# A change to a kernel

A Trainium2 kernel in raw Bass. Each change is traced through the code before it is run; then its result is given, and at the end why.

## The kernel

This version passes the check below. Parts that the changes do not touch are left out, as marked.

~~~python
import concourse.bass as bass
from concourse import mybir
from contextlib import ExitStack
def conv_attn_hybrid_kernel(nc, x, norm_w, norm_b, wq, bq, wk, bk, wv, bv_rows, wo, bo,
                            l1_wqT, l1_bq, l1_wkvT, l1_bkv_rows, router_w, router_b_rows,
                            expert_w, expert_b3, c_ident, c_center, c_mean, c_group, c_sel, c_lower,
                c_edges, out):
    fp32, bf16, fp16, i32 = mybir.dt.float32, mybir.dt.bfloat16, mybir.dt.float16, mybir.dt.int32
    ALU = mybir.AluOpType
    ACT = mybir.ActivationFunctionType
    AX = mybir.AxisListType
    B, C, N = x.shape
    P = 128
    T = 512
    NCH = N // T
    KT = N // P
    NP = KT // 2
    E = router_w.shape[1]
    GPARTS = 3
    NB = N // 256
    GN_EPS = LN_EPS = 1e-5
    TOP = 16384.0
    RSQRT_SEED = float(0x5F3759DF)
    RSQRT_STEPS = 12
    LAG = 3
    PREP_STEPS = 27
    H_STEP = 21
    GATE_STEPS = 15
    ctx = ExitStack()
    with ctx:
        def sb(name, shape, dt=fp32):
            return ctx.enter_context(nc.sbuf_tensor(name, shape, dt))
        def pb(name, shape):
            return ctx.enter_context(nc.psum_tensor(name, shape, fp32))
        def sem(name):
            return ctx.enter_context(nc.semaphore(name))
        ident = sb("ident", [P, P])
# ... lines 38 to 40 left out
        group = sb("group", [P, P])
        ones = sb("ones", [P, P])
# ... lines 43 to 45 left out
        wq_s, wk_s, wv_s, wo_s = (sb(n, [P, P]) for n in ("wq_s", "wk_s", "wv_s", "wo_s"))
        wq1_s = sb("wq1_s", [P, P])
        wkv1_s = sb("wkv1_s", [P, 2 * P])
        cols = sb("cols", [P, 6])
        gw_c, gb_c, bq_c, bk_c, bo_c, bq1_c = (cols[:, i:i + 1] for i in range(6))
        bv_s = sb("bv_s", [P, P])
# ... lines 52 to 56 left out
        xs = sb("xs", [P, N])
        qh, ql, kh, kl = (sb(n, [P, N], fp16) for n in ("qh", "ql", "kh", "kl"))
        vs = sb("vs", [P, KT, P])
        st = sb("st", [P, NP, 2 * T])
        self32 = st[0:E * GPARTS, NP - 1, 0:E * P]
        temps = st[:, :, :].rearrange("p a n -> p (a n)")
        h = temps[:, 0:N]
        qf, kf = temps[:, N:2 * N], temps[:, 2 * N:3 * N]
        qkf = temps[:, N:3 * N].rearrange("p (a n) -> p a n", a=2)
        bstats = sb("bstats", [P, NCH, 6])
        chst = sb("chst", [P, 2])
        gst = sb("gst", [P, 2])
        gsm = sb("gsm", [P, 8])
        amx = sb("amx", [P, 2, NCH])
        am2 = sb("am2", [P, 2])
        amr = sb("amr", [2, 1])
        amd = sb("amd", [2, 2])
        ag = sb("ag", [P, 2])
        iv = sb("iv", [P, 2])
        sc = sb("sc", [P, 1])
        acc = sb("acc", [P, 2, T])
        mx = acc[:, 0, :]
# ... lines 79 to 106 left out
        SB = 3
        psS = pb("psS", [P, SB, T])
        psM = pb("psM", [P, T])
        psO = pb("psO", [P, T])
        ps0 = pb("ps0", [P, T])
        ps1 = pb("ps1", [P, T])
        ps2 = pb("ps2", [P, T])
        consts_loaded, consts_made, x_loaded = sem("consts_loaded"), sem("consts_made"), sem("x_loaded")
        prep_step, group_summed, h_read = sem("prep_step"), sem("group_summed"), sem("h_read")
        q_made, kv_made = sem("q_made"), sem("kv_made")
        q_stored, kv_held, absmax_taken, absmax_turned = (
            sem(n) for n in ("q_stored", "kv_held", "absmax_taken", "absmax_turned"))
        absmax_shared, high_parts, low_parts = sem("absmax_shared"), sem("high_parts"), sem("low_parts")
        scores_ready, scores_copied, max_taken, shifted = (
            sem(n) for n in ("scores_ready", "scores_copied", "max_taken", "shifted"))
        probs_ready, pv_done, rows_added = sem("probs_ready"), sem("pv_done"), sem("rows_added")
# ... lines 123 to 126 left out
        heads_copied, heads_normed, heads_mixed, layer0_out = (
            sem(n) for n in ("heads_copied", "heads_normed", "heads_mixed", "layer0_out"))
# ... lines 129 to 136 left out
        gates_turned, gates_stored, gate_spread, gated, expert_done, result_ready, stored = (
            sem(n) for n in ("gates_turned", "gates_stored", "gate_spread", "gated", "expert_done",
                             "result_ready", "stored"))
        block = ctx.enter_context(nc.Block())
        n_const = [0]
        def walk(eng, prepare, first_scores, chunk, side):
            def image(b, n0, first):
                prepare(b, n0)
                first_scores(b, n0)
                if first:
                    for c in range(NCH - 2):
                        chunk(b, c, c, c % 2, 2)
                else:
                    chunk(b, 0, n0, 0, 2)
                    chunk(b, 1, n0 + 1, 1, 2)
                    with eng.Fori(1, NCH // 2 - 1) as twos:
                        c = twos * 2
                        chunk(b, c, n0 + c, 0, 2)
                        chunk(b, c + 1, n0 + c + 1, 1, 2)
                chunk(b, NCH - 2, n0 + NCH - 2, 0, 1)
                chunk(b, NCH - 1, n0 + NCH - 1, 1, 0)
            image(0, 0, True)
            with eng.Fori(1, B) as b:
                image(b, b * NCH, False)
            for n in range(B * NCH, B * NCH + LAG):
                for j in range(NP):
                    side(n, n % NCH, n % 2, j)
        def has(n, lag):
            return not isinstance(n, int) or lag <= n < B * NCH + lag
        def tile_in_image(c, back):
            return (c - back) % NCH if isinstance(c, int) else c - back
        @block.sync
        def _(sp):
            def const(dst, src):
                sp.dma_start(dst, src).then_inc(consts_loaded, 16)
                n_const[0] += 16
            for i, v in enumerate((norm_w, norm_b, bq, bk, bo, l1_bq)):
                const(cols[:, i:i + 1], v)
            for dst, src in ((group, c_group), (wq_s, wq), (wk_s, wk), (wv_s, wv), (bv_s, bv_rows)):
                const(dst[:, :], src)
            def load_x(b):
                sp.dma_start(xs[:, :], x[bass.ds(b, 1), :, :].rearrange("a c n -> (a c) n")).then_inc(x_loaded, 16)
            def store(m, b, j):
                sp.wait_ge(result_ready, m + 1)
                sp.dma_start(out[bass.ds(b, 1), :, j * T:(j + 1) * T].rearrange("a c n -> (a c) n"),
                             ob[:, :]).then_inc(stored, 16)
            load_x(0)
            for dst, src in ((ident, c_ident), (center, c_center), (wo_s, wo), (lower, c_lower), (wq1_s, l1_wqT),
                             (wkv1_s, l1_wkvT), (bkv1_s, l1_bkv_rows), (rw_s, router_w), (rb_s, router_b_rows),
                             (eb_s, expert_b3), (meancol, c_mean)):
                const(dst[:, :], src)
            const(self32, c_sel)
            const(edges[:, :, :].rearrange("p a n -> p (a n)"), c_edges)
            const(ew_s[:, :, :], expert_w.rearrange("e d c -> d e c"))
            for m in range(NCH - LAG):
                store(m, 0, m)
            with sp.Fori(1, B) as b:
                sp.wait_ge(layer0_out, b * NCH)
                load_x(b)
                for m in range(NCH - LAG, NCH):
                    store((b - 1) * NCH + m, b - 1, m)
                for m in range(NCH - LAG):
                    store(b * NCH + m, b, m)
            for m in range(NCH - LAG, NCH):
                store((B - 1) * NCH + m, B - 1, m)
            sp.wait_ge(stored, 16 * B * NCH)
        CONSTS = n_const[0]
        @block.gpsimd
        def _(pool):
            nc.gpsimd.memset(ones[:, :], 1.0).then_inc(consts_made, 1)
            def ln_diagonal(k, m):
                pool.wait_ge(rsqrt_step[k], RSQRT_STEPS * m + RSQRT_STEPS)
                if not (isinstance(m, int) and m == 0):
                    pool.wait_ge(ln_spread[k], m)
                nc.gpsimd.tensor_tensor(dgn[:, :, :], ident[:, :].unsqueeze(1).to_broadcast([P, 4, P]),
                                        rsm[k][:, 3, :].unsqueeze(2).to_broadcast([P, 4, P]),
                                        ALU.mult).then_inc(ln_diag[k], 1)
# ... lines 214 to 226 left out
            def mask_edges(m):
                pool.wait_ge(l1_kv_stored, 2 * m + 2)
                for s in (0, 1):
                    last = nc.gpsimd.tensor_tensor(v3[:, :, 2 * s, :], v3[:, :, 1, :],
                                                   edges[:, s, :].unsqueeze(2).to_broadcast([P, 4, P]), ALU.mult)
                last.then_inc(edges_masked, 1)
            def side(n, c, par, j):
                if j == 3 and has(n, 1):
                    ln_diagonal(0, n - 1)
                if j == 8 and has(n, 1):
                    mask_edges(n - 1)
                if j == 15 and has(n, 2):
                    ln_diagonal(1, n - 2)
            def chunk(b, c, n, par, ahead):
                for j in range(NP):
                    if j:
                        add_rows(n, j)
                    side(n, c, par, j)
                fold_rows(n)
            pool.wait_ge(consts_loaded, CONSTS)
            walk(pool, lambda b, n0: None, lambda b, n0: None, chunk, side)
        @block.scalar
        def _(act):
            act.wait_ge(consts_loaded, CONSTS)
            nc.scalar.activation(sel[:, :, :].rearrange("p a n -> p (a n)"), self32, ACT.Copy).then_inc(consts_made, 1)
            nc.scalar.activation(identb[:, :], ident[:, :], ACT.Copy).then_inc(consts_made, 1)
            def prepare(b, n0):
                for t in range(NCH):
                    act.wait_ge(q_made, NCH * b + t + 1)
                    nc.scalar.activation(qf[:, t * T:(t + 1) * T], psS[:, t % 2, :], ACT.Identity,
                                         bias=bq_c).then_inc(q_stored, 1)
                act.wait_ge(prep_step, PREP_STEPS * b + PREP_STEPS)
                for dst, src, s in ((kh, kf, 1), (qh, qf, 0)):
                    nc.scalar.activation(dst[:, :], src, ACT.Copy, scale=iv[:, s:s + 1]).then_inc(high_parts, 1)
            def copy_scores(n, k, first):
                act.wait_ge(scores_ready, KT * n + k + 1)
                if not first:
                    act.wait_ge(pv_done, NP * (n - 1) + k // 2 + 1)
                    act.wait_ge(rows_added, NP * (n - 1) + max(k // 2, 1))
                nc.scalar.activation(st[:, k // 2, (k % 2) * T:(k % 2 + 1) * T], psS[:, k % SB, :],
                                     ACT.Copy).then_inc(scores_copied, 1)
            def exponentiate(n, j):
                act.wait_ge(shifted, NP * n + j + 1)
                nc.scalar.activation(st[:, j, :], st[:, j, :], ACT.Exp, scale=sc[:, :]).then_inc(probs_ready, 1)
            def first_scores(b, n0):
                act.wait_ge(low_parts, 2 * b + 2)
                for k in range(KT):
                    copy_scores(n0, k, True)
            def ln_center(k, m):
                act.wait_ge(centered[k], m + 1)
                nc.scalar.activation(xc[:, :], ps0[:, :], ACT.Copy).then_inc(center_copied[k], 1)
                act.wait_ge(center_copied[k], m + 1)
                nc.scalar.activation(sq[:, :], xc[:, :], ACT.Square).then_inc(squared[k], 1)
            def l1_query(m, par):
                act.wait_ge(l1_q_made, m + 1)
                nc.scalar.activation(q1[:, par, :], ps0[:, :], ACT.Identity, bias=bq1_c).then_inc(l1_q_stored, 1)
            def scale_window(m, j, tiles_added):
                act.wait_ge(window_added, 4 * tiles_added)
# ... lines 285 to 295 left out
            def copy_heads(n):
                act.wait_ge(pv_done, NP * n + NP)
                nc.scalar.activation(osb[:, :], psO[:, :], ACT.Copy).then_inc(heads_copied, 1)
            def side(n, c, par, j):
                if has(n, 1):
                    if j == 1:
                        ln_center(0, n - 1)
                    if j == 5:
                        l1_query(n - 1, 1 - par)
                if has(n, 2):
                    if j == 11:
                        scale_window(n - 2, tile_in_image(c, 2), min(n, B * NCH) if isinstance(n, int) else n)
                    if j == 13:
                        ln_center(1, n - 2)
                if has(n, 3):
                    if j == 1:
                        exp_logits(n - 3)
                    if j == 3:
                        store_gates(n - 3)
            def chunk(b, c, n, par, ahead):
                for j in range(3):
                    exponentiate(n, j)
                for j in range(NP):
                    if ahead:
                        copy_scores(n + 1, 2 * j, False)
                        copy_scores(n + 1, 2 * j + 1, False)
                    side(n, c, par, j)
                    if j + 3 < NP:
                        exponentiate(n, j + 3)
                copy_heads(n)
            walk(act, prepare, first_scores, chunk, side)
        @block.vector
        def _(dve):
            v = nc.vector
            dve.wait_ge(consts_loaded, CONSTS)
            def rsqrt(var, s, step, base, k0):
                def link(ins):
                    ins.then_inc(step, 1)
                    link.k += 1
                    dve.wait_ge(step, base + link.k)
                link.k = k0
                link(v.tensor_scalar(s[1].bitcast(i32), s[0].bitcast(i32), 1, None, ALU.logical_shift_right))
# ... lines 338 to 340 left out
                    link(v.scalar_tensor_tensor(s[2], s[1], -0.5, s[0], ALU.mult, ALU.mult))
                    link(v.scalar_tensor_tensor(s[3], s[2], 1.5, s[3], ALU.add, ALU.mult))
                return link.k
            def prepare(b, n0):
                base = PREP_STEPS * b
                k = 0
                def link(ins):
                    nonlocal k
                    ins.then_inc(prep_step, 1)
                    k += 1
                    dve.wait_ge(prep_step, base + k)
                dve.wait_ge(x_loaded, 16 * b + 16)
                for t in range(NCH):
                    last = v.bn_stats(bstats[:, t, :], xs[:, t * T:(t + 1) * T])
                if not isinstance(b, int):
                    dve.wait_ge(window_scaled, n0 - 2)
                link(last)
                v.memset(mst[:, 0:2 * P], 0.0).then_inc(prep_step, 1)
                k += 1
                link(v.bn_aggr(chst[:, :], bstats[:, :, :].rearrange("p a n -> p (a n)")))
                link(v.scalar_tensor_tensor(chst[:, 1:2], chst[:, 0:1], chst[:, 0:1], chst[:, 1:2], ALU.mult, ALU.add))
                dve.wait_ge(group_summed, b + 1)
                link(v.tensor_copy(gst[:, :], ps0[:, 0:2]))
                s = [gsm[:, i:i + 1] for i in range(8)]
                link(v.scalar_tensor_tensor(s[4], gst[:, 0:1], gst[:, 0:1], gst[:, 1:2], ALU.mult, ALU.subtract))
                link(v.tensor_scalar(s[0], s[4], -1.0, GN_EPS, ALU.mult, ALU.add))
                k = rsqrt(None, s, prep_step, base, k)
                link(v.tensor_tensor(s[5], s[3], gw_c, ALU.mult))
                link(v.scalar_tensor_tensor(s[6], gst[:, 0:1], s[5], gb_c, ALU.mult, ALU.subtract))
                if not isinstance(b, int):
                    dve.wait_ge(pv_done, NP * n0)
                    dve.wait_ge(rows_added, NP * n0)
                link(v.tensor_scalar(h, xs[:, :], s[5], s[6], ALU.mult, ALU.subtract))
                for t in range(NCH):
                    i = NCH * b + t
                    tile = slice(t * T, (t + 1) * T)
                    dve.wait_ge(kv_made, i + 1)
                    v.tensor_scalar(kf[:, tile], (psS[:, 2, :], psM[:, :])[t % 2], bk_c, None, ALU.add).then_inc(kv_held, 1)
                    v.tensor_tensor(vs[:, 4 * t:4 * t + 4, :], (ps0, ps1)[t % 2][:, :].rearrange("p (a n) -> p a n", a=4),
                                    bv_s[:, :].unsqueeze(1).to_broadcast([P, 4, P]), ALU.add).then_inc(kv_held, 1)
                    dve.wait_ge(q_stored, i + 1)
                    dve.wait_ge(kv_held, 2 * i + 2)
                    last = v.tensor_reduce(amx[:, :, t:t + 1], qkf[:, :, tile], AX.X, ALU.max,
                                           apply_absolute_value=True)
                link(last)
                v.tensor_reduce(am2[:, :].unsqueeze(2), amx[:, :, :], AX.X, ALU.max).then_inc(absmax_taken, 1)
                dve.wait_ge(absmax_turned, b + 1)
                link(v.tensor_reduce(amr[:, :], ps0[0:2, 0:P], AX.X, ALU.max))
                v.tensor_scalar(amd[:, :], ident[0:2, 0:2], amr[:, :], None, ALU.mult).then_inc(prep_step, 1)
                k += 1
                dve.wait_ge(absmax_shared, b + 1)
                link(v.tensor_scalar(ag[:, :], ps0[:, 0:2], 1e-30, None, ALU.max))
                v.tensor_scalar(sc[:, :], ag[:, 0:1], ag[:, 1:2], float(C) ** -0.5 / TOP ** 2, ALU.mult, ALU.mult)
                link(v.reciprocal(iv[:, :], ag[:, :]))
                v.tensor_scalar(iv[:, :], iv[:, :], TOP, None, ALU.mult).then_inc(prep_step, 1)
                k += 1
                assert k == PREP_STEPS, k
                dve.wait_ge(prep_step, base + PREP_STEPS)
                for i, (lo, hi, src, s) in enumerate(((kl, kh, kf, 1), (ql, qh, qf, 0))):
                    dve.wait_ge(high_parts, 2 * b + i + 1)
                    v.scalar_tensor_tensor(lo[:, :], src, iv[:, s:s + 1], hi[:, :], ALU.mult,
                                           ALU.subtract).then_inc(low_parts, 1)
            def take_max(n, k):
                dve.wait_ge(scores_copied, KT * n + k + 1)
                half = acc[:, k % 2, :]
                if k < 2:
                    v.tensor_copy(half, psS[:, k % SB, :]).then_inc(max_taken, 1)
                else:
                    dve.wait_ge(max_taken, KT * n + k - 1)
                    v.tensor_tensor(half, psS[:, k % SB, :], half, ALU.max).then_inc(max_taken, 1)
            def fold_max(n):
                dve.wait_ge(max_taken, KT * n + KT)
# ... lines 413 to 416 left out
            def query_maxima(n):
                dve.wait_ge(max_turned, n + 1)
                v.tensor_reduce(mq[:, :].unsqueeze(2), ps1[:, :].rearrange("p (a n) -> p a n", a=4), AX.X,
                                ALU.max).then_inc(query_max, 1)
                dve.wait_ge(query_max, n + 1)
                if not (isinstance(n, int) and n == 0):
                    dve.wait_ge(max_spread, n)
                diagonal(dgm, mq[:, :]).then_inc(max_diag, 1)
# ... lines 425 to 435 left out
            def residual(c, n, par):
                dve.wait_ge(heads_mixed, n + 1)
                v.scalar_tensor_tensor(tt[:, par, :], ps1[:, :], bo_c, xs[:, bass.ds(c * T, T)], ALU.add,
                                       ALU.add).then_inc(layer0_out, 1)
            def shift(n, j):
                if j == 0:
                    dve.wait_ge(max_spread, n + 1)
                pair = st[:, j, :].rearrange("p (a n) -> p a n", a=2)
                v.tensor_tensor(pair, pair, psM[:, :].unsqueeze(1).to_broadcast([P, 2, T]),
                                ALU.subtract).then_inc(shifted, 1)
            def first_scores(b, n0):
                for k in range(KT):
                    take_max(n0, k)
                fold_max(n0)
                query_maxima(n0)
# ... lines 451 to 481 left out
                def link(ins):
                    ins.then_inc(gate_step, 1)
                    link.k += 1
                    dve.wait_ge(gate_step, GATE_STEPS * m + link.k)
# ... lines 486 to 518 left out
            def gate_input(m, e):
                dve.wait_ge(gate_spread, E * m + e + 1)
                if e >= 2:
                    dve.wait_ge(expert_done, E * m + e - 1)
                v.tensor_tensor(zg[:, e % 2, :], ps2[:, :], z[:, :], ALU.mult).then_inc(gated, 1)
# ... lines 524 to 528 left out
            def side(n, c, par, j):
                if has(n, 1):
                    if j == 2:
                        ln_rsqrt(0, n - 1)
                    if j == 4:
                        ln_scale(0, n - 1, y)
                    if j in (6, 7):
                        l1_keys_values(n - 1, j - 6)
                    if j in (9, 10):
                        add_windows(n - 1, tile_in_image(c, 1), j - 9)
                if has(n, 3):
                    if j == 0:
                        ln_scale(1, n - 3, z)
                    if j == 1:
                        gate_logits(n - 3)
                    if j == 2:
                        gate_weights(n - 3)
                    if 4 <= j < 4 + E:
                        gate_input(n - 3, j - 4)
                    if j == 12:
                        result(n - 3)
                if has(n, 2):
                    if j == 12:
                        l1_residual(n - 2, par)
                    if j == 14:
                        ln_rsqrt(1, n - 2)
            def chunk(b, c, n, par, ahead):
                for j in range(4):
                    shift(n, j)
                    if j == 2 and not (isinstance(c, int) and c == 0):
                        residual(c - 1, n - 1, 1 - par)
                for j in range(NP):
                    if ahead:
                        take_max(n + 1, 2 * j)
                        take_max(n + 1, 2 * j + 1)
                    side(n, c, par, j)
                    if j + 4 < NP:
                        shift(n, j + 4)
                if ahead:
                    fold_max(n + 1)
                invert_sums(n)
                if ahead:
                    query_maxima(n + 1)
                norm_heads(n)
                if not ahead:
                    residual(c, n, par)
            walk(dve, prepare, first_scores, chunk, side)
        @block.tensor
        def _(pe):
            mm = nc.tensor.matmul
            pe.wait_ge(consts_loaded, CONSTS)
            pe.wait_ge(consts_made, 3)
            def prepare(b, n0):
                pe.wait_ge(prep_step, PREP_STEPS * b + 4)
                mm(ps0[:, 0:2], group[:, :], chst[:, :], start=True, stop=True).then_inc(group_summed, 1)
                pe.wait_ge(prep_step, PREP_STEPS * b + H_STEP)
                for t in range(NCH):
                    i = NCH * b + t
                    tile = slice(t * T, (t + 1) * T)
                    if t >= 2:
                        pe.wait_ge(q_stored, i - 1)
                        pe.wait_ge(kv_held, 2 * i - 2)
                    mm(psS[:, t % 2, :], wq_s[:, :], h[:, tile], start=True, stop=True).then_inc(q_made, 1)
                    mm((psS[:, 2, :], psM[:, :])[t % 2], wk_s[:, :], h[:, tile], start=True, stop=True)
                    for u in range(4):
                        last = mm((ps0, ps1)[t % 2][:, u * P:(u + 1) * P], h[:, t * T + u * P:t * T + (u + 1) * P],
                                  wv_s[:, :], start=True, stop=True)
                    last.then_inc(kv_made, 1)
                pe.wait_ge(absmax_taken, b + 1)
                mm(ps0[0:2, 0:P], am2[:, :], ident[:, :], start=True, stop=True).then_inc(absmax_turned, 1)
                pe.wait_ge(prep_step, PREP_STEPS * b + PREP_STEPS - 3)
                mm(ps0[:, 0:2], ones[0:2, :], amd[:, :], start=True, stop=True).then_inc(absmax_shared, 1)
            def scores(n, c, k, after_image=False):
                if k >= SB:
                    pe.wait_ge(max_taken, KT * n + k - SB + 1)
                elif not after_image:
                    pe.wait_ge(max_taken, KT * (n - 1) + KT - (KT - 1 - k) % SB)
                qs = bass.ds(c * T, T)
                key = slice(k * P, (k + 1) * P)
                dst = psS[:, k % SB, :]
                mm(dst, kh[:, key], qh[:, qs], start=True, stop=False)
                mm(dst, kh[:, key], ql[:, qs], start=False, stop=False)
                mm(dst, kl[:, key], qh[:, qs], start=False, stop=True).then_inc(scores_ready, 1)
# ... lines 612 to 619 left out
            def turn_max(n):
                pe.wait_ge(max_folded, n + 1)
                for u in range(4):
                    last = nc.tensor.transpose(ps1[:, u * P:(u + 1) * P], mx[:, u * P:(u + 1) * P], ident[:, :])
                last.then_inc(max_turned, 1)
# ... lines 625 to 628 left out
            def sum_rows(n):
                pe.wait_ge(rows_added, NP * n + NP)
                for u in range(4):
                    last = mm(ps2[:, u:u + 1], rs[:, u * P:(u + 1) * P], ones[:, 0:1], start=True, stop=True)
                last.then_inc(sums_ready, 1)
            def spread_sums(n):
                pe.wait_ge(sums_diag, n + 1)
                mm(ps2[:, :], ones[:, :], dgl[:, :, :].rearrange("p a n -> p (a n)"), start=True,
                   stop=True).then_inc(sums_spread, 1)
            def mix_heads(n):
                pe.wait_ge(heads_normed, n + 1)
                mm(ps1[:, :], wo_s[:, :], osb[:, :], start=True, stop=True).then_inc(heads_mixed, 1)
            def first_scores(b, n0):
                pe.wait_ge(low_parts, 2 * b + 2)
                for k in range(KT):
                    scores(n0, 0, k, True)
                turn_max(n0)
                for k in range(SB):
                    scores(n0 + 1, 1, k)
                spread_max(n0)
            def ln_center(k, m, src, ready):
                pe.wait_ge(ready, m + 1)
                if k == 0 and not (isinstance(m, int) and m < 2):
                    pe.wait_ge(normed[1], m - 1)
                mm(ps0[:, :], center[:, :], src, start=True, stop=True).then_inc(centered[k], 1)
# ... lines 654 to 702 left out
            def spread_gate(m, e):
                if e:
                    pe.wait_ge(gated, E * m + e)
                mm(ps2[:, :], sel[:, e, :], gT[:, :], start=True, stop=True).then_inc(gate_spread, 1)
            def expert(m, e):
                pe.wait_ge(gated, E * m + e + 1)
                mm(ps1[:, :], ew_s[:, e, :], zg[:, e % 2, :], start=False, stop=(e == E - 1)).then_inc(expert_done, 1)
            def side(n, c, par, j):
                if has(n, 3):
                    if j == 0:
                        ln_spread_rsqrt(1, n - 3)
                    if j == 1:
                        router(n - 3)
                    if j == 3:
                        turn_gates(n - 3)
                    if j == 4:
                        expert_bias(n - 3)
                        spread_gate(n - 3, 0)
                    if 4 < j < 4 + E:
                        spread_gate(n - 3, j - 4)
                        expert(n - 3, j - 5)
                    if j == 4 + E:
                        expert(n - 3, E - 1)
                if has(n, 1):
                    if j == 1:
# ... lines 728 to 736 left out
                    if j in (9, 10):
                        l1_block(n - 1, j - 9)
                if has(n, 2):
                    if j == 12:
                        l1_attend(n - 2, par)
                    if j == 13:
                        ln_center(1, n - 2, t1[:, :], t1_ready)
                    if j == 14:
                        ln_variance(1, n - 2)
            def chunk(b, c, n, par, ahead):
                for j in range(NP):
                    values(n, j)
                    if ahead:
                        for k in (2 * j, 2 * j + 1):
                            if k >= SB:
                                scores(n + 1, c + 1, k)
                    side(n, c, par, j)
                if has(n, 3):
                    pe.wait_ge(result_ready, n - 2)
                sum_rows(n)
                if ahead:
                    turn_max(n + 1)
                if ahead == 2:
                    for k in range(SB):
                        scores(n + 2, c + 2, k)
                if ahead:
                    spread_max(n + 1)
                spread_sums(n)
                mix_heads(n)
            walk(pe, prepare, first_scores, chunk, side)
def kernel(**inputs):
    import numpy as np
# ... lines 769 to 780 left out
    group = np.zeros((c, c), f)
# ... lines 782 to 795 left out
    arrays = {
# ... lines 797 to 807 left out
        "expert_b3": np.ascontiguousarray(np.tile(arr("L1_ffn_expert_b"), (3, 1))),
# ... lines 809 to 813 left out
    args = [nc.dram_tensor(n, a.shape, mybir.dt.float32, kind="ExternalInput").ap() for n, a in arrays.items()]
    args.append(nc.dram_tensor("out", (b, c, hh * ww), mybir.dt.float32, kind="ExternalOutput").ap())
# ... lines 816 to 819 left out
~~~

## The check

Each version is built for the chip and then run in the instruction-level simulator with its race detector on. The run must end, and the outputs must be finite and agree with the reference within bounds. A version can fail by a data race, a semaphore race, a deadlock, NaN or inf, wrong values, a read of memory that it has not written, or a refusal by the build. The simulator fills memory that was never written with NaN and refuses most reads of bytes that still belong to an earlier tile.

## Change 1, to the kernel above

~~~diff
--- before.py
+++ after.py
@@ -14,17 +14,19 @@
     T = 512
     NCH = N // T
     KT = N // P
+    GROUP_CH = 4
     NP = KT // 2
     E = router_w.shape[1]
     GPARTS = 3
     NB = N // 256
     GN_EPS = LN_EPS = 1e-5
-    TOP = 16384.0
+    XHAT_MAX = float(GROUP_CH * N) ** 0.5
+    TOP = 32768.0
     RSQRT_SEED = float(0x5F3759DF)
     RSQRT_STEPS = 12
     LAG = 3
-    PREP_STEPS = 27
-    H_STEP = 21
+    SETUP_STEPS = 13
+    PREP_STEPS = 20
     GATE_STEPS = 15
     ctx = ExitStack()
     with ctx:
@@ -61,18 +63,19 @@
         self32 = st[0:E * GPARTS, NP - 1, 0:E * P]
         temps = st[:, :, :].rearrange("p a n -> p (a n)")
         h = temps[:, 0:N]
-        qf, kf = temps[:, N:2 * N], temps[:, 2 * N:3 * N]
-        qkf = temps[:, N:3 * N].rearrange("p (a n) -> p a n", a=2)
+        wabs = temps[:, N:N + 2 * P].rearrange("p (a n) -> p a n", a=2)
         bstats = sb("bstats", [P, NCH, 6])
         chst = sb("chst", [P, 2])
         gst = sb("gst", [P, 2])
         gsm = sb("gsm", [P, 8])
-        amx = sb("amx", [P, 2, NCH])
-        am2 = sb("am2", [P, 2])
+        cabs = sb("cabs", [P, 4])
+        most = sb("most", [P, 1])
+        bound = sb("bound", [P, 2])
         amr = sb("amr", [2, 1])
         amd = sb("amd", [2, 2])
         ag = sb("ag", [P, 2])
-        iv = sb("iv", [P, 2])
+        pw = sb("pw", [P, 2])
+        ipw = sb("ipw", [P, 2])
         sc = sb("sc", [P, 1])
         acc = sb("acc", [P, 2, T])
         mx = acc[:, 0, :]
@@ -112,11 +115,11 @@
         ps1 = pb("ps1", [P, T])
         ps2 = pb("ps2", [P, T])
         consts_loaded, consts_made, x_loaded = sem("consts_loaded"), sem("consts_made"), sem("x_loaded")
-        prep_step, group_summed, h_read = sem("prep_step"), sem("group_summed"), sem("h_read")
-        q_made, kv_made = sem("q_made"), sem("kv_made")
-        q_stored, kv_held, absmax_taken, absmax_turned = (
-            sem(n) for n in ("q_stored", "kv_held", "absmax_taken", "absmax_turned"))
-        absmax_shared, high_parts, low_parts = sem("absmax_shared"), sem("high_parts"), sem("low_parts")
+        setup_step, abs_made, bounds_made, bounds_turned, bounds_shared = (
+            sem(n) for n in ("setup_step", "abs_made", "bounds_made", "bounds_turned", "bounds_shared"))
+        prep_step, group_summed, h_ready = sem("prep_step"), sem("group_summed"), sem("h_ready")
+        q_made, k_made, v_made = sem("q_made"), sem("k_made"), sem("v_made")
+        high_parts, low_parts, v_stored = sem("high_parts"), sem("low_parts"), sem("v_stored")
         scores_ready, scores_copied, max_taken, shifted = (
             sem(n) for n in ("scores_ready", "scores_copied", "max_taken", "shifted"))
         probs_ready, pv_done, rows_added = sem("probs_ready"), sem("pv_done"), sem("rows_added")
@@ -159,7 +162,7 @@
             with eng.Fori(1, B) as b:
                 image(b, b * NCH, False)
             for n in range(B * NCH, B * NCH + LAG):
-                for j in range(NP):
+                for j in range(NP + 1):
                     side(n, n % NCH, n % 2, j)
         def has(n, lag):
             return not isinstance(n, int) or lag <= n < B * NCH + lag
@@ -174,13 +177,18 @@
                 const(cols[:, i:i + 1], v)
             for dst, src in ((group, c_group), (wq_s, wq), (wk_s, wk), (wv_s, wv), (bv_s, bv_rows)):
                 const(dst[:, :], src)
-            def load_x(b):
-                sp.dma_start(xs[:, :], x[bass.ds(b, 1), :, :].rearrange("a c n -> (a c) n")).then_inc(x_loaded, 16)
+            def load_x(b, t):
+                tile = slice(t * T, (t + 1) * T)
+                sp.dma_start(xs[:, tile], x[bass.ds(b, 1), :, tile].rearrange("a c n -> (a c) n")).then_inc(x_loaded, 16)
+            def next_x(b, t):
+                sp.wait_ge(layer0_out, b * NCH + t + 1)
+                load_x(b + 1, t)
             def store(m, b, j):
                 sp.wait_ge(result_ready, m + 1)
                 sp.dma_start(out[bass.ds(b, 1), :, j * T:(j + 1) * T].rearrange("a c n -> (a c) n"),
                              ob[:, :]).then_inc(stored, 16)
-            load_x(0)
+            for t in range(NCH):
+                load_x(0, t)
             for dst, src in ((ident, c_ident), (center, c_center), (wo_s, wo), (lower, c_lower), (wq1_s, l1_wqT),
                              (wkv1_s, l1_wkvT), (bkv1_s, l1_bkv_rows), (rw_s, router_w), (rb_s, router_b_rows),
                              (eb_s, expert_b3), (meancol, c_mean)):
@@ -188,17 +196,17 @@
             const(self32, c_sel)
             const(edges[:, :, :].rearrange("p a n -> p (a n)"), c_edges)
             const(ew_s[:, :, :], expert_w.rearrange("e d c -> d e c"))
-            for m in range(NCH - LAG):
-                store(m, 0, m)
-            with sp.Fori(1, B) as b:
-                sp.wait_ge(layer0_out, b * NCH)
-                load_x(b)
-                for m in range(NCH - LAG, NCH):
-                    store((b - 1) * NCH + m, b - 1, m)
-                for m in range(NCH - LAG):
-                    store(b * NCH + m, b, m)
-            for m in range(NCH - LAG, NCH):
-                store((B - 1) * NCH + m, B - 1, m)
+            for t in range(NCH):
+                next_x(0, t)
+                if t >= LAG - 1:
+                    store(t - LAG + 1, 0, t - LAG + 1)
+            with sp.Fori(1, B - 1) as b:
+                for t in range(NCH):
+                    next_x(b, t)
+                    m = t - LAG + 1
+                    store(b * NCH + m, b if m >= 0 else b - 1, m % NCH)
+            for m in range((B - 1) * NCH - LAG + 1, B * NCH):
+                store(m, m // NCH, m % NCH)
             sp.wait_ge(stored, 16 * B * NCH)
         CONSTS = n_const[0]
         @block.gpsimd
@@ -235,7 +243,7 @@
                     ln_diagonal(0, n - 1)
                 if j == 8 and has(n, 1):
                     mask_edges(n - 1)
-                if j == 15 and has(n, 2):
+                if j == NP and has(n, 2):
                     ln_diagonal(1, n - 2)
             def chunk(b, c, n, par, ahead):
                 for j in range(NP):
@@ -243,6 +251,7 @@
                         add_rows(n, j)
                     side(n, c, par, j)
                 fold_rows(n)
+                side(n, c, par, NP)
             pool.wait_ge(consts_loaded, CONSTS)
             walk(pool, lambda b, n0: None, lambda b, n0: None, chunk, side)
         @block.scalar
@@ -250,14 +259,20 @@
             act.wait_ge(consts_loaded, CONSTS)
             nc.scalar.activation(sel[:, :, :].rearrange("p a n -> p (a n)"), self32, ACT.Copy).then_inc(consts_made, 1)
             nc.scalar.activation(identb[:, :], ident[:, :], ACT.Copy).then_inc(consts_made, 1)
+            nc.scalar.activation(wabs[:, 0, :], wq_s[:, :], ACT.Abs).then_inc(abs_made, 1)
+            nc.scalar.activation(wabs[:, 1, :], wk_s[:, :], ACT.Abs).then_inc(abs_made, 1)
+            nc.scalar.activation(cabs[:, :], cols[:, 0:4], ACT.Abs).then_inc(abs_made, 1)
+            act.wait_ge(setup_step, SETUP_STEPS)
             def prepare(b, n0):
                 for t in range(NCH):
-                    act.wait_ge(q_made, NCH * b + t + 1)
-                    nc.scalar.activation(qf[:, t * T:(t + 1) * T], psS[:, t % 2, :], ACT.Identity,
-                                         bias=bq_c).then_inc(q_stored, 1)
-                act.wait_ge(prep_step, PREP_STEPS * b + PREP_STEPS)
-                for dst, src, s in ((kh, kf, 1), (qh, qf, 0)):
-                    nc.scalar.activation(dst[:, :], src, ACT.Copy, scale=iv[:, s:s + 1]).then_inc(high_parts, 1)
+                    i = NCH * b + t
+                    tile = slice(t * T, (t + 1) * T)
+                    act.wait_ge(k_made, i + 1)
+                    nc.scalar.activation(kh[:, tile], (psS[:, 2, :], psM[:, :])[t % 2], ACT.Identity,
+                                         bias=bk_c).then_inc(high_parts, 1)
+                    act.wait_ge(q_made, i + 1)
+                    nc.scalar.activation(qh[:, tile], psS[:, t % 2, :], ACT.Identity,
+                                         bias=bq_c).then_inc(high_parts, 1)
             def copy_scores(n, k, first):
                 act.wait_ge(scores_ready, KT * n + k + 1)
                 if not first:
@@ -269,7 +284,6 @@
                 act.wait_ge(shifted, NP * n + j + 1)
                 nc.scalar.activation(st[:, j, :], st[:, j, :], ACT.Exp, scale=sc[:, :]).then_inc(probs_ready, 1)
             def first_scores(b, n0):
-                act.wait_ge(low_parts, 2 * b + 2)
                 for k in range(KT):
                     copy_scores(n0, k, True)
             def ln_center(k, m):
@@ -303,14 +317,14 @@
                     if j == 5:
                         l1_query(n - 1, 1 - par)
                 if has(n, 2):
-                    if j == 11:
+                    if j == 12:
                         scale_window(n - 2, tile_in_image(c, 2), min(n, B * NCH) if isinstance(n, int) else n)
-                    if j == 13:
+                    if j == 14:
                         ln_center(1, n - 2)
                 if has(n, 3):
                     if j == 1:
                         exp_logits(n - 3)
-                    if j == 3:
+                    if j == 4:
                         store_gates(n - 3)
             def chunk(b, c, n, par, ahead):
                 for j in range(3):
@@ -341,6 +355,32 @@
                     link(v.scalar_tensor_tensor(s[2], s[1], -0.5, s[0], ALU.mult, ALU.mult))
                     link(v.scalar_tensor_tensor(s[3], s[2], 1.5, s[3], ALU.add, ALU.mult))
                 return link.k
+            def setup():
+                k = 0
+                def link(ins):
+                    nonlocal k
+                    ins.then_inc(setup_step, 1)
+                    k += 1
+                    dve.wait_ge(setup_step, k)
+                dve.wait_ge(abs_made, 3)
+                link(v.scalar_tensor_tensor(most[:, :], cabs[:, 0:1], XHAT_MAX, cabs[:, 1:2], ALU.mult, ALU.add))
+                dve.wait_ge(bounds_made, 1)
+                link(v.tensor_tensor(bound[:, :], ps0[:, 0:2], cabs[:, 2:4], ALU.add))
+                dve.wait_ge(bounds_turned, 1)
+                link(v.tensor_reduce(amr[:, :], ps0[0:2, 0:P], AX.X, ALU.max))
+                link(v.tensor_scalar(amd[:, :], ident[0:2, 0:2], amr[:, :], None, ALU.mult))
+                dve.wait_ge(bounds_shared, 1)
+                link(v.tensor_scalar(ag[:, :], ps0[:, 0:2], 1e-15, 1.0 / TOP, ALU.max, ALU.mult))
+                link(v.reciprocal(ipw[:, :], ag[:, :]))
+                link(v.tensor_scalar(pw[:, :].bitcast(i32), ipw[:, :].bitcast(i32), 0x7F800000, None, ALU.bitwise_and))
+                link(v.reciprocal(ipw[:, :], pw[:, :]))
+                link(v.tensor_scalar(sc[:, :], ipw[:, 0:1], ipw[:, 1:2], float(C) ** -0.5, ALU.mult, ALU.mult))
+                link(v.tensor_scalar(wq_s[:, :], wq_s[:, :], pw[:, 0:1], None, ALU.mult))
+                link(v.tensor_scalar(wk_s[:, :], wk_s[:, :], pw[:, 1:2], None, ALU.mult))
+                link(v.tensor_scalar(bq_c, bq_c, pw[:, 0:1], None, ALU.mult))
+                link(v.tensor_scalar(bk_c, bk_c, pw[:, 1:2], None, ALU.mult))
+                assert k == SETUP_STEPS, k
+            setup()
             def prepare(b, n0):
                 base = PREP_STEPS * b
                 k = 0
@@ -349,8 +389,8 @@
                     ins.then_inc(prep_step, 1)
                     k += 1
                     dve.wait_ge(prep_step, base + k)
-                dve.wait_ge(x_loaded, 16 * b + 16)
                 for t in range(NCH):
+                    dve.wait_ge(x_loaded, 16 * (NCH * b + t + 1))
                     last = v.bn_stats(bstats[:, t, :], xs[:, t * T:(t + 1) * T])
                 if not isinstance(b, int):
                     dve.wait_ge(window_scaled, n0 - 2)
@@ -360,7 +400,7 @@
                 link(v.bn_aggr(chst[:, :], bstats[:, :, :].rearrange("p a n -> p (a n)")))
                 link(v.scalar_tensor_tensor(chst[:, 1:2], chst[:, 0:1], chst[:, 0:1], chst[:, 1:2], ALU.mult, ALU.add))
                 dve.wait_ge(group_summed, b + 1)
-                link(v.tensor_copy(gst[:, :], ps0[:, 0:2]))
+                link(v.tensor_copy(gst[:, :], ps1[:, 0:2]))
                 s = [gsm[:, i:i + 1] for i in range(8)]
                 link(v.scalar_tensor_tensor(s[4], gst[:, 0:1], gst[:, 0:1], gst[:, 1:2], ALU.mult, ALU.subtract))
                 link(v.tensor_scalar(s[0], s[4], -1.0, GN_EPS, ALU.mult, ALU.add))
@@ -370,35 +410,25 @@
                 if not isinstance(b, int):
                     dve.wait_ge(pv_done, NP * n0)
                     dve.wait_ge(rows_added, NP * n0)
-                link(v.tensor_scalar(h, xs[:, :], s[5], s[6], ALU.mult, ALU.subtract))
+                def normalise(t):
+                    tile = slice(t * T, (t + 1) * T)
+                    v.tensor_scalar(h[:, tile], xs[:, tile], s[5], s[6], ALU.mult, ALU.subtract).then_inc(h_ready, 1)
+                assert k == PREP_STEPS, k
+                normalise(0)
+                normalise(1)
                 for t in range(NCH):
                     i = NCH * b + t
                     tile = slice(t * T, (t + 1) * T)
-                    dve.wait_ge(kv_made, i + 1)
-                    v.tensor_scalar(kf[:, tile], (psS[:, 2, :], psM[:, :])[t % 2], bk_c, None, ALU.add).then_inc(kv_held, 1)
-                    v.tensor_tensor(vs[:, 4 * t:4 * t + 4, :], (ps0, ps1)[t % 2][:, :].rearrange("p (a n) -> p a n", a=4),
-                                    bv_s[:, :].unsqueeze(1).to_broadcast([P, 4, P]), ALU.add).then_inc(kv_held, 1)
-                    dve.wait_ge(q_stored, i + 1)
-                    dve.wait_ge(kv_held, 2 * i + 2)
-                    last = v.tensor_reduce(amx[:, :, t:t + 1], qkf[:, :, tile], AX.X, ALU.max,
-                                           apply_absolute_value=True)
-                link(last)
-                v.tensor_reduce(am2[:, :].unsqueeze(2), amx[:, :, :], AX.X, ALU.max).then_inc(absmax_taken, 1)
-                dve.wait_ge(absmax_turned, b + 1)
-                link(v.tensor_reduce(amr[:, :], ps0[0:2, 0:P], AX.X, ALU.max))
-                v.tensor_scalar(amd[:, :], ident[0:2, 0:2], amr[:, :], None, ALU.mult).then_inc(prep_step, 1)
-                k += 1
-                dve.wait_ge(absmax_shared, b + 1)
-                link(v.tensor_scalar(ag[:, :], ps0[:, 0:2], 1e-30, None, ALU.max))
-                v.tensor_scalar(sc[:, :], ag[:, 0:1], ag[:, 1:2], float(C) ** -0.5 / TOP ** 2, ALU.mult, ALU.mult)
-                link(v.reciprocal(iv[:, :], ag[:, :]))
-                v.tensor_scalar(iv[:, :], iv[:, :], TOP, None, ALU.mult).then_inc(prep_step, 1)
-                k += 1
-                assert k == PREP_STEPS, k
-                dve.wait_ge(prep_step, base + PREP_STEPS)
-                for i, (lo, hi, src, s) in enumerate(((kl, kh, kf, 1), (ql, qh, qf, 0))):
-                    dve.wait_ge(high_parts, 2 * b + i + 1)
-                    v.scalar_tensor_tensor(lo[:, :], src, iv[:, s:s + 1], hi[:, :], ALU.mult,
+                    if t + 2 < NCH:
+                        normalise(t + 2)
+                    dve.wait_ge(v_made, i + 1)
+                    v.tensor_tensor(vs[:, 4 * t:4 * t + 4, :], (ps1, ps2)[t % 2][:, :].rearrange("p (a n) -> p a n", a=4),
+                                    bv_s[:, :].unsqueeze(1).to_broadcast([P, 4, P]), ALU.add).then_inc(v_stored, 1)
+                    dve.wait_ge(high_parts, 2 * i + 1)
+                    v.scalar_tensor_tensor(kl[:, tile], (psS[:, 2, :], psM[:, :])[t % 2], bk_c, kh[:, tile], ALU.add,
+                                           ALU.subtract).then_inc(low_parts, 1)
+                    dve.wait_ge(high_parts, 2 * i + 2)
+                    v.scalar_tensor_tensor(ql[:, tile], psS[:, t % 2, :], bq_c, qh[:, tile], ALU.add,
                                            ALU.subtract).then_inc(low_parts, 1)
             def take_max(n, k):
                 dve.wait_ge(scores_copied, KT * n + k + 1)
@@ -543,20 +573,20 @@
                         gate_logits(n - 3)
                     if j == 2:
                         gate_weights(n - 3)
-                    if 4 <= j < 4 + E:
-                        gate_input(n - 3, j - 4)
-                    if j == 12:
+                    if 5 <= j < 5 + E:
+                        gate_input(n - 3, j - 5)
+                    if j == 13:
                         result(n - 3)
                 if has(n, 2):
-                    if j == 12:
+                    if j == 13:
                         l1_residual(n - 2, par)
-                    if j == 14:
+                    if j == 15:
                         ln_rsqrt(1, n - 2)
             def chunk(b, c, n, par, ahead):
                 for j in range(4):
                     shift(n, j)
-                    if j == 2 and not (isinstance(c, int) and c == 0):
-                        residual(c - 1, n - 1, 1 - par)
+                if not (isinstance(c, int) and c == 0):
+                    residual(c - 1, n - 1, 1 - par)
                 for j in range(NP):
                     if ahead:
                         take_max(n + 1, 2 * j)
@@ -566,9 +596,8 @@
                         shift(n, j + 4)
                 if ahead:
                     fold_max(n + 1)
+                    query_maxima(n + 1)
                 invert_sums(n)
-                if ahead:
-                    query_maxima(n + 1)
                 norm_heads(n)
                 if not ahead:
                     residual(c, n, par)
@@ -578,26 +607,33 @@
             mm = nc.tensor.matmul
             pe.wait_ge(consts_loaded, CONSTS)
             pe.wait_ge(consts_made, 3)
+            pe.wait_ge(abs_made, 3)
+            pe.wait_ge(setup_step, 1)
+            for i in range(2):
+                last = mm(ps0[:, i:i + 1], wabs[:, i, :], most[:, :], start=True, stop=True)
+            last.then_inc(bounds_made, 1)
+            pe.wait_ge(setup_step, 2)
+            mm(ps0[0:2, 0:P], bound[:, :], ident[:, :], start=True, stop=True).then_inc(bounds_turned, 1)
+            pe.wait_ge(setup_step, 4)
+            mm(ps0[:, 0:2], ones[0:2, :], amd[:, :], start=True, stop=True).then_inc(bounds_shared, 1)
+            pe.wait_ge(setup_step, SETUP_STEPS)
             def prepare(b, n0):
                 pe.wait_ge(prep_step, PREP_STEPS * b + 4)
-                mm(ps0[:, 0:2], group[:, :], chst[:, :], start=True, stop=True).then_inc(group_summed, 1)
-                pe.wait_ge(prep_step, PREP_STEPS * b + H_STEP)
+                mm(ps1[:, 0:2], group[:, :], chst[:, :], start=True, stop=True).then_inc(group_summed, 1)
                 for t in range(NCH):
                     i = NCH * b + t
                     tile = slice(t * T, (t + 1) * T)
+                    pe.wait_ge(h_ready, i + 1)
                     if t >= 2:
-                        pe.wait_ge(q_stored, i - 1)
-                        pe.wait_ge(kv_held, 2 * i - 2)
+                        pe.wait_ge(v_stored, i - 1)
+                    for u in range(4):
+                        last = mm((ps1, ps2)[t % 2][:, u * P:(u + 1) * P], h[:, t * T + u * P:t * T + (u + 1) * P],
+                                  wv_s[:, :], start=True, stop=True)
+                    last.then_inc(v_made, 1)
+                    if t >= 2:
+                        pe.wait_ge(low_parts, 2 * i - 2)
+                    mm((psS[:, 2, :], psM[:, :])[t % 2], wk_s[:, :], h[:, tile], start=True, stop=True).then_inc(k_made, 1)
                     mm(psS[:, t % 2, :], wq_s[:, :], h[:, tile], start=True, stop=True).then_inc(q_made, 1)
-                    mm((psS[:, 2, :], psM[:, :])[t % 2], wk_s[:, :], h[:, tile], start=True, stop=True)
-                    for u in range(4):
-                        last = mm((ps0, ps1)[t % 2][:, u * P:(u + 1) * P], h[:, t * T + u * P:t * T + (u + 1) * P],
-                                  wv_s[:, :], start=True, stop=True)
-                    last.then_inc(kv_made, 1)
-                pe.wait_ge(absmax_taken, b + 1)
-                mm(ps0[0:2, 0:P], am2[:, :], ident[:, :], start=True, stop=True).then_inc(absmax_turned, 1)
-                pe.wait_ge(prep_step, PREP_STEPS * b + PREP_STEPS - 3)
-                mm(ps0[:, 0:2], ones[0:2, :], amd[:, :], start=True, stop=True).then_inc(absmax_shared, 1)
             def scores(n, c, k, after_image=False):
                 if k >= SB:
                     pe.wait_ge(max_taken, KT * n + k - SB + 1)
@@ -639,7 +675,8 @@
                 pe.wait_ge(heads_normed, n + 1)
                 mm(ps1[:, :], wo_s[:, :], osb[:, :], start=True, stop=True).then_inc(heads_mixed, 1)
             def first_scores(b, n0):
-                pe.wait_ge(low_parts, 2 * b + 2)
+                pe.wait_ge(low_parts, 2 * NCH * b + 2 * NCH)
+                pe.wait_ge(v_stored, NCH * b + NCH)
                 for k in range(KT):
                     scores(n0, 0, k, True)
                 turn_max(n0)
@@ -713,15 +750,15 @@
                         ln_spread_rsqrt(1, n - 3)
                     if j == 1:
                         router(n - 3)
-                    if j == 3:
+                    if j == 4:
                         turn_gates(n - 3)
-                    if j == 4:
+                    if j == 5:
                         expert_bias(n - 3)
                         spread_gate(n - 3, 0)
-                    if 4 < j < 4 + E:
-                        spread_gate(n - 3, j - 4)
-                        expert(n - 3, j - 5)
-                    if j == 4 + E:
+                    if 5 < j < 5 + E:
+                        spread_gate(n - 3, j - 5)
+                        expert(n - 3, j - 6)
+                    if j == 5 + E:
                         expert(n - 3, E - 1)
                 if has(n, 1):
                     if j == 1:
@@ -737,32 +774,35 @@
                     if j in (9, 10):
                         l1_block(n - 1, j - 9)
                 if has(n, 2):
-                    if j == 12:
+                    if j == 13:
                         l1_attend(n - 2, par)
-                    if j == 13:
+                    if j == 14:
                         ln_center(1, n - 2, t1[:, :], t1_ready)
-                    if j == 14:
+                    if j == 15:
                         ln_variance(1, n - 2)
             def chunk(b, c, n, par, ahead):
+                side(n, c, par, 0)
                 for j in range(NP):
                     values(n, j)
+                    if j == 0 and not (isinstance(c, int) and c == 0):
+                        mix_heads(n - 1)
                     if ahead:
                         for k in (2 * j, 2 * j + 1):
                             if k >= SB:
                                 scores(n + 1, c + 1, k)
-                    side(n, c, par, j)
-                if has(n, 3):
-                    pe.wait_ge(result_ready, n - 2)
-                sum_rows(n)
+                    if j:
+                        side(n, c, par, j)
                 if ahead:
                     turn_max(n + 1)
                 if ahead == 2:
                     for k in range(SB):
                         scores(n + 2, c + 2, k)
+                sum_rows(n)
                 if ahead:
                     spread_max(n + 1)
                 spread_sums(n)
-                mix_heads(n)
+                if not ahead:
+                    mix_heads(n)
             walk(pe, prepare, first_scores, chunk, side)
 def kernel(**inputs):
     import numpy as np
~~~

### Trace

**Step 1. The diff in order.**
- Constants: GROUP_CH, XHAT_MAX, TOP 32768, SETUP_STEPS 13, PREP_STEPS 20.
- Buffers: qf, kf, amx, am2 and iv go; wabs (inside st), cabs, most, bound, pw and ipw come.
- Semaphores: setup, abs, bounds, h_ready, k_made, v_made and v_stored come.
- walk: the tail runs NP+1 sides.
- SP: x is loaded in NCH tiles on x_loaded, and stores are interleaved with the loads.
- Pool: ln_diagonal(1) moves to j == NP.
- ACT: Abs copies, kh and qh straight from PSUM, side slots shifted.
- DVE: setup(), tiled normalise, kl and ql from PSUM, query_maxima before invert_sums.
- PE: bounds matmuls, group sums in ps1, V in ps1/ps2, mix_heads and sum_rows moved, the result_ready wait dropped.

**Step 2. Sizes.** Slots of PE and DVE reach j = 15 and ACT's `exponentiate` covers NP pairs. With NP = 16, KT = 32, N = 4096 and NCH = 8. st holds 16 × 1024 fp32. wabs lies at 4096..4351 (pair 4), self32 in pair 15: disjoint. SBUF shrinkage and growth are a few bytes.

**Step 3. Setup count.** The links are most 1, bound 2, amr 3, amd 4, ag 5, reciprocal 6, mask 7, reciprocal 8, sc 9, wq 10, wk 11, bq 12, bk 13. That equals SETUP_STEPS. DVE waits `abs_made, 3` before any write to weights, so ACT's reads are finished. PE's bound matmuls wait setup_step 1, the transpose waits 2 (bound has been read from ps0), the spread waits 4 (amr read at 3). PE waits 13 before using wq_s and wk_s, and ACT waits 13 before using the scaled biases. Every new name has a writer first.

**Step 4. Setup values.** `ag` is bound/32768, `ipw` its reciprocal, and 0x7F800000 keeps sign-free exponent bits, so pw is a power of two not above TOP/bound. The Trainium skill's DVE scalar-operand page says a bitwise immediate is a raw 32-bit pattern, and the constant is below 2^31. `sc` is 1/(pwq·pwk·sqrt C), which undoes the scaling. fp16 stays finite at or below 32768; a loose bound still leaves a high and low part with enough bits.

**Step 5. Prep count.** The old H_STEP was 21 with h as the last link, so 20 steps precede h. The six later links took it to 27. With all seven removed, 20 matches the assert.

**Step 6. Prepare, PSUM slots.** At t = 2, i = 2: V goes to ps1 after `v_stored, 1`, K to psS[2] after `low_parts, 2`, which is tile 0's kl and ql. At t = 7, i = 7: low_parts 12 covers tiles through 5. Each DVE low part waits its own high part (2i+1, 2i+2), so ACT has left the bank. Group sums in ps1: V's first matmul waits h_ready, issued after the gst link. first_scores waits low_parts 16(b+1) and v_stored 8(b+1). These close.

**Step 7. Overwriting kh and qh.** Could ACT write kh while old scores read it? k_made comes from a matmul behind those reads, and the TensorE page states matmuls complete in program order. h itself is rewritten after pv_done and rows_added.

**Step 8. values(n,0) before mix_heads(n-1).** values is left out. psO is overwritten before the heads_normed wait. The probabilities it consumes come from exponentiate(n,0), placed on ACT after copy_heads(n-1). Moreover, that exponentiate waits shift(n,0), which DVE issues after norm_heads(n-1). osb is rewritten by copy_heads(n) only after `pv_done, NP*n+NP`, behind mix_heads(n-1) on PE.

**Step 9. Dropped result_ready wait.** ps1 holds the expert sum. The next writer, turn_max(n+1), waits max_folded, which DVE's fold_max raises after side j = 13, where result runs. Without ahead, mix_heads waits heads_normed, also later on DVE. ps2 for sum_rows: the last expert waited gated. The bank of ln_spread_rsqrt is not printed; ln_center's `normed[1]` wait before ps0 suggests ps0, and nothing printed contradicts it.

**Step 10. Shifted slots.** gate_input(e) sits at j = 5+e, spread_gate(e) at the same j, expert(e-1) at the same j, and the last expert at 5+E with result at 13, so E = 8 keeps the old alignment. Center 14, variance 15, rsqrt 15 and Pool's diagonal at 16 stay in order. The tail's j = 16 serves only Pool.

**Step 11. End of chunk.** PE: turn_max(n+1), three scores, sum_rows(n), spread_max(n+1), spread_sums(n). DVE: fold_max, query_maxima, invert_sums. Each wait names work already issued by the partner; no cycle shows.

**Step 12. SP loop.** For t = 7 of image 0, next_x waits layer0_out 8, raised at the end of chunk 7, and loads before store(5), whose result arrives in chunk 8. The final stores run from (B-1)·8-2 to B·8-1, contiguous with the loop. xs tile t is overwritten only after residual of that tile. Neither order nor deadlock fails here.

**Step 13. x_loaded.** SP now runs `for t in range(NCH): load_x(0, t)` with no wait between: eight DMAs in flight, each `.then_inc(x_loaded, 16)`. DVE waits `x_loaded, 16 * (NCH*b + t + 1)`: 16, then 32, up to 128. Is 16 proof that tile 0 has landed? The skill's DMA page says each DMA raises its semaphore by up to sixteen separate engine increments, completion is not FIFO per issuing engine, and with two DMAs in flight on one semaphore an intermediate threshold can be filled by the later DMA. So value 16 can consist of, say, 15 from tile 0 and 1 from tile 1. Only 128 is unambiguous.

**Step 14. What might close it.** `consts_loaded, CONSTS` is waited on first by DVE, and most constants are issued after the x tiles. That semaphore counts other DMAs, and issue order on the queue is not completion order, so it proves nothing about x_loaded. The old code had one load in flight per wait. In later images the loads of tiles 1 to 7 are spaced by layer0_out, yet none waits for the previous load to land.

**Step 15. Weighing.** The arithmetic, bank reuse and slot shifts hold on the printed lines. The x_loaded wait of 16 in the first prepare can be met by increments of different DMAs. It occurs at the start of every run, ahead of any other doubt. The forecast is a semaphore race on x_loaded; the data would likely be right if the detector accepted same-queue order.

Verdict before the run: it fails with a semaphore race (chance of passing: 22 in 100).

### Result

The version failed with a semaphore race.

~~~text
SemaphoreRace: DVE (I-6508) waits for semaphore $102 x_loaded >= 240, which can be met by SP (I-106) (incremented it to 240) and also by SP (I-110) (incremented it to 256): on hardware the wait may pass after either.
~~~

## Trying a fix

Steps 13 and 14 found it. The message shows image 1: 240 is b = 1, t = 6, which I-106 reaches with tile 6; I-110 reaches 256 with tile 7, whose `layer0_out` wait proves no landing. One semaphore per tile leaves neither count interchangeable, in every image.

~~~diff
--- before.py
+++ after.py
@@ -115,5 +115,6 @@
         ps1 = pb("ps1", [P, T])
         ps2 = pb("ps2", [P, T])
-        consts_loaded, consts_made, x_loaded = sem("consts_loaded"), sem("consts_made"), sem("x_loaded")
+        consts_loaded, consts_made = sem("consts_loaded"), sem("consts_made")
+        x_loaded = [sem(f"x_loaded{t}") for t in range(NCH)]
         setup_step, abs_made, bounds_made, bounds_turned, bounds_shared = (
             sem(n) for n in ("setup_step", "abs_made", "bounds_made", "bounds_turned", "bounds_shared"))
@@ -180,5 +181,5 @@
             def load_x(b, t):
                 tile = slice(t * T, (t + 1) * T)
-                sp.dma_start(xs[:, tile], x[bass.ds(b, 1), :, tile].rearrange("a c n -> (a c) n")).then_inc(x_loaded, 16)
+                sp.dma_start(xs[:, tile], x[bass.ds(b, 1), :, tile].rearrange("a c n -> (a c) n")).then_inc(x_loaded[t], 16)
             def next_x(b, t):
                 sp.wait_ge(layer0_out, b * NCH + t + 1)
@@ -391,5 +392,5 @@
                     dve.wait_ge(prep_step, base + k)
                 for t in range(NCH):
-                    dve.wait_ge(x_loaded, 16 * (NCH * b + t + 1))
+                    dve.wait_ge(x_loaded[t], 16 * b + 16)
                     last = v.bn_stats(bstats[:, t, :], xs[:, t * T:(t + 1) * T])
                 if not isinstance(b, int):
~~~

Each `x_loaded[t]` gets 16 per image. Its next load waits `layer0_out`, raised by the tile's `residual`, which DVE issues after its wait on that semaphore, so no uncounted increment can meet it. Seven more semaphores should fit, though left-out lines hide the total. The remaining risk is a second fault in later images, in the moved PE slots or the `ps1` and `ps2` reuse, or wrong values from the looser bound. Chance of passing: 80 in 100.

The patched version passed the check.

The run confirms that one semaphore per tile cures the fault in the simulator; the patched version was not run on a chip. The per-tile loads and the per-tile start of `bn_stats` are kept. It takes seven more semaphores with `NCH` = 8, and the run shows that they fit. No order between the loads is added.

## Why change 1 failed

Settled from the tools' source: an increment that a wait did not count is safe when it is ordered after the wait, or after the increments that the wait counted. Before the change each image had one load, and the next load's `layer0_out` came only after DVE's wait for it. After the change tile 7's load waits only for a `layer0_out` that DVE raises before its wait of 240, so its increment is ordered after neither that wait nor tile 6's landing.

A chip could be harmed (not run): `bn_stats` could read the previous image's bytes in tile 6. The Trainium skill's DMA page reports such stale reads on trn2.

The trace in hindsight. The forecast of a semaphore race on `x_loaded` was right. Step 13 decided it, and step 14's remark on later images, "yet none waits for the previous load to land", is the case reported.

Step 15 is off on place: "It occurs at the start of every run, ahead of any other doubt". The message names a wait in image 1, not the wait of 16. Step 14's "so it proves nothing about x_loaded" is false for image 0. Constants such as `ident` follow the x tiles on the same queue and, with 128 partitions, use the same 16 engines. A completion increment lands only after every earlier write from its engine, so DVE's wait on `consts_loaded, CONSTS` means that image 0's tiles have landed. Why the message names no earlier wait of image 1 is not printed.

Step 3's "amr read at 3" is false: link 3 writes `amr` from `ps0`, and link 4 reads it.

Steps 2, 6, 10, 12 and 13 assume sizes not printed, as does reading 240 as tile 6; steps 8, 9 and 11 lean on partly left-out helpers. The passing run of the patched version settles their doubts for the simulator only.

To carry over. When one DMA load is split into several that increment one semaphore, check every intermediate threshold: unless each load that the wait does not count is ordered after the wait or after the landing of those that it counts, or the waiter knows of that landing in another way, only the total of all loads that can have been issued is sure proof that the counted ones have landed. Where the waits are to stay per piece with the loads in flight together, one semaphore for each piece is a cure, as long as its next load is ordered after the wait.
